# A change to a kernel

A Trainium2 kernel in raw Bass. Each change is traced through the code before it is run; then its result is given, and at the end why.

## The inputs

From the reference program:

~~~python
kernel_name = 'mk_prb_d1_jaxref_r8_880fde'
_drawn_inputs = setup_inputs
def setup_inputs(seed: int=0):
    np.random.seed(seed)
    _w = jnp.asarray
    def _L0_attn_setup():
        import jax, jax.numpy as jnp
        import numpy as np
        N_HEADS = 16
        D_HEAD = 128
        D_MODEL = 256
        MAXLEN = 256
        key = jax.random.key(seed)
        ks = jax.random.split(key, 9)
        b, t = (2, 256)
        hd = N_HEADS * D_HEAD
        init = 0.02
        return {'x': jax.random.normal(ks[0], (b, t, D_MODEL), dtype=jnp.float32), 'Wq': jax.random.normal(ks[1], (D_MODEL, hd), dtype=jnp.float32) * init, 'bq': jnp.zeros((hd,), dtype=jnp.float32), 'Wk': jax.random.normal(ks[2], (D_MODEL, hd), dtype=jnp.float32) * init, 'bk': jnp.zeros((hd,), dtype=jnp.float32), 'Wv': jax.random.normal(ks[3], (D_MODEL, hd), dtype=jnp.float32) * init, 'bv': jnp.zeros((hd,), dtype=jnp.float32), 'Wo': jax.random.normal(ks[4], (hd, D_MODEL), dtype=jnp.float32) * init, 'bo': jnp.zeros((D_MODEL,), dtype=jnp.float32)}
    _L0_attn_in = _L0_attn_setup()
    def _L0_ffn_setup():
        import jax, jax.numpy as jnp
        import numpy as np
        TOPK = 6
        CAP = 128
        ROUTE_SCALE = 1.0
        key = jax.random.key(seed)
        k = jax.random.split(key, 6)
        B, T, C = (2, 256, 256)
        E, H, HS = (64, 32, 64)
        std = 0.01
        return {'x': jax.random.normal(k[0], (B, T, C), jnp.float32), 'w_gate': jax.random.normal(k[1], (C, E), jnp.float32) * std, 'w_shared_up': jax.random.normal(k[2], (C, 2 * HS), jnp.float32) * std, 'w_shared_down': jax.random.normal(k[3], (HS, C), jnp.float32) * std, 'w_up': jax.random.normal(k[4], (E, C, 2 * H), jnp.float32) * std, 'w_down': jax.random.normal(k[5], (E, H, C), jnp.float32) * std}
    _L0_ffn_in = _L0_ffn_setup()
    _d = {'L0_attn_x': _L0_attn_in['x'], 'L0_attn_Wq': _L0_attn_in['Wq'], 'L0_attn_bq': _L0_attn_in['bq'], 'L0_attn_Wk': _L0_attn_in['Wk'], 'L0_attn_bk': _L0_attn_in['bk'], 'L0_attn_Wv': _L0_attn_in['Wv'], 'L0_attn_bv': _L0_attn_in['bv'], 'L0_attn_Wo': _L0_attn_in['Wo'], 'L0_attn_bo': _L0_attn_in['bo'], 'L0_ffn_w_gate': _L0_ffn_in['w_gate'], 'L0_ffn_w_shared_up': _L0_ffn_in['w_shared_up'], 'L0_ffn_w_shared_down': _L0_ffn_in['w_shared_down'], 'L0_ffn_w_up': _L0_ffn_in['w_up'], 'L0_ffn_w_down': _L0_ffn_in['w_down']}
    _x0 = _d['L0_attn_x']
    _d['L0_attn_x'] = jax.random.normal(jax.random.fold_in(jax.random.key(seed), 1), (4, 1024, 256), dtype=_x0.dtype)
    del _x0
    return _d
def setup_inputs(seed=0):
    import zlib
    import numpy as np
    out = dict(_drawn_inputs(seed))
    spreads = {'L0_attn_bq': (0.0, 0.8),
     'L0_attn_bk': (0.0, 0.8),
     'L0_attn_bv': (0.0, 0.1),
     'L0_attn_bo': (0.0, 0.1)}
    factors = {'L0_attn_Wq': 8.0,
     'L0_attn_Wk': 8.0,
     'L0_ffn_w_gate': 8.0,
     'L0_ffn_w_shared_up': 8.0,
     'L0_ffn_w_shared_down': 8.0,
     'L0_ffn_w_up': 8.0,
     'L0_ffn_w_down': 8.0}
    for name, (base, spread) in spreads.items():
        noise = np.random.default_rng([zlib.crc32(name.encode()), seed]).standard_normal(out[name].shape)
        drawn = base * np.exp(spread * noise) if base else spread * noise
        out[name] = jnp.asarray(drawn.astype(out[name].dtype))
    for name, factor in factors.items():
        out[name] = (out[name] * factor).astype(out[name].dtype)
    return out
~~~

## The kernel

This version passes the check below. Parts that the changes do not touch are left out, as marked.

~~~python
from contextlib import ExitStack
import concourse.bass as bass
from concourse import mybir
F32 = mybir.dt.float32
BF16 = mybir.dt.bfloat16
F16 = mybir.dt.float16
RMAX = bass.bass_isa.ReduceOp.max
U32 = mybir.dt.uint32
ALU = mybir.AluOpType
ACT = mybir.ActivationFunctionType
AX = mybir.AxisListType
P = 128
TOPK = 6
CAP = 128
EPS = 1e-5
MASKED = -3.0e38
LOGIT_LOW, LOGIT_HIGH = -104.0, 16.7
XN_BOUND = 16.0
TOP = 15
O_SHIFT = 2.0 ** -10
def causal_attention_with_moe(nc, x, Wq, bq, Wk, bk, Wv, bv, Wo, bo, w_gate, w_sup, w_sdown, w_up, w_down, out):
    B, T, C = x.shape
    HD = Wq.shape[1]
    D = 128
    H = HD // D
    SCALE = float(D) ** -0.5
    KC = C // P
    NT = B * T // P
    TB = T // P
    TPH = T // H
    E = w_gate.shape[1]
    HE = w_down.shape[1]
    HS = w_sdown.shape[0]
    G4 = 4
    NG = NT // G4
    EG = 4
    SLOTS = E * CAP
    assert C == 256 and T == 1024 and H == 16 and E == 64 and EG * HE == P and H * D == HD
    xn_d = nc.dram_tensor("xn_rows", (NT * P, C), F32, kind="Internal").ap()
    xnT_d = nc.dram_tensor("xn_columns", (P, 2, KC, NT * P), F16, kind="Internal").ap()
    routed_d = nc.dram_tensor("routed", (P, NT, C), F32, kind="Internal").ap()
    disp_d = nc.dram_tensor("dispatched", (SLOTS, C), F32, kind="Internal").ap()
    eout_d = nc.dram_tensor("expert_out", (SLOTS + P, C), F32, kind="Internal").ap()
    x_v = x.rearrange("b (t p) c -> p (b t) c", p=P)
    out_v = out.rearrange("b (t p) c -> p (b t) c", p=P)
    with ExitStack() as ctx:
        def sb(name, shape, dt=F32):
            return ctx.enter_context(nc.sbuf_tensor(name, shape, dt))
        def sem(name):
            return ctx.enter_context(nc.semaphore(name))
# ... lines 51 to 53 left out
        ident = sb("ident", [P, P])
# ... lines 55 to 76 left out
        ps_s = ctx.enter_context(nc.psum_tensor("ps_s", [P, 2, 2 * 512], F32))
        ps_t = ctx.enter_context(nc.psum_tensor("ps_t", [P, 2, 512], F32))
        ps_o = ctx.enter_context(nc.psum_tensor("ps_o", [P, 512], F32))
        ps_y = ctx.enter_context(nc.psum_tensor("ps_y", [P, 512], F32))
# ... lines 81 to 123 left out
        max_step = sem("max_step")
        max_ready = sem("max_ready")
        p_ready = sem("p_ready")
        t_done = sem("t_done")
        t_high = sem("t_high")
        t_ready = sem("t_ready")
        o_done = sem("o_done")
        o_high = sem("o_high")
        o_ready = sem("o_ready")
# ... lines 133 to 163 left out
        eo_stored = sem("eo_stored")
# ... lines 165 to 172 left out
        def psb(name, shape, dt=F32):
            return pro.enter_context(nc.sbuf_tensor(name, shape, dt))
# ... lines 175 to 222 left out
        vh = sb("vh", [P, 2, 2, TB * D], F16)
# ... lines 224 to 227 left out
        yscale = sb("yscale", [P, TB])
        tmp = ExitStack()
        prob = tmp.enter_context(nc.sbuf_tensor("prob", [P, 2, T], F32))
        probT = tmp.enter_context(nc.sbuf_tensor("probT", [P, 2, 2, T], F16))
        oT = tmp.enter_context(nc.sbuf_tensor("oT", [P, 2, 2, P], F16))
        oF = tmp.enter_context(nc.sbuf_tensor("oF", [P, 2, P], F32))
        tmp.close()
# ... lines 235 to 241 left out
        eo = sb("eo", [P, 2, EG, C])
        W_IN = 16 * 8
        WSTEPS = 8 + 9 + 7
        T_RING = [("T", 0, 0), ("T", 1, 0), ("T", 2, 0), ("V", 0, 0), ("T", 3, 0), ("V", 1, 0)]
        T_RING += [("T", j, c) for j in range(4, TB) for c in range(2)]
        V_RING = [n for n, (what, _, _) in enumerate(T_RING) if what == "V"]
        RING = len(T_RING)
        def ring_count(i, n, project=True):
            left_out = 0 if project else sum(what == "V" for what, _, _ in T_RING[:n])
            return RING * i + n - left_out + 3
        def bank_count(i, n, project=True):
            m = n - 2
            while not project and m >= 0 and T_RING[m][0] == "V":
                m -= 2
            return RING * i + n + 1 if m < 0 else ring_count(i, m, project)
        S_SLOT = [0, 1, 0, 0, 0, 1, 0, 1]
        block = ctx.enter_context(nc.Block())
        views = [Wq.rearrange("(k p) n -> p k n", p=P), Wk.rearrange("(k p) n -> p k n", p=P),
                 Wv.rearrange("(k p) n -> p k n", p=P), Wo.rearrange("(h d) c -> d h c", d=D)]
        @block.sync
        def _(sp):
            sp.dma_start(resid[:, 0:NT // 2, :], x_v[:, 0:NT // 2, :]).then_inc(x_in, 16)
            sp.dma_start(resid[:, NT // 2:, :], x_v[:, NT // 2:, :]).then_inc(x_in, 16)
            sp.dma_start(w_gs[:, :, 0:E], w_gate.rearrange("(k p) n -> p k n", p=P)).then_inc(w_in, 16)
            sp.dma_start(w_gs[:, :, E:], w_sup.rearrange("(k p) n -> p k n", p=P)).then_inc(w_in, 16)
            for n in range(2):
                sp.dma_start(stg[n].rearrange("p (k n) -> p k n", k=KC), views[n]).then_inc(wload[n], 16)
            for n in range(2):
                sp.dma_start(w_sd[n * HS:(n + 1) * HS, :], w_sdown).then_inc(w_in, 16)
            sp.dma_start(bqT[:], bq.rearrange("(m d) -> d m", d=D)).then_inc(w_in, 16)
            sp.dma_start(bkT[:], bk.rearrange("(m d) -> d m", d=D)).then_inc(w_in, 16)
            sp.dma_start(bvT[:], bv.rearrange("(m d) -> d m", d=D)).then_inc(w_in, 16)
            sp.dma_start(cvec[:], bo.partition_broadcast(P)).then_inc(w_in, 16)
            with sp.Fori(0, NG) as g:
                sp.wait_ge(xn_ready, G4 * g + G4)
                sp.dma_start(xn_d.rearrange("(t p) c -> p t c", p=P)[:, bass.ds(g * G4, G4), :], xn[:]).then_inc(xn_stored, 16)
                sp.wait_ge(xn_low, KC * g + KC)
                for n in range(2):
                    sp.dma_start(xnT_d[:, n, :, bass.ds(g * (G4 * P), G4 * P)], xnth[:, n, :, :]).then_inc(xt_stored, 16)
            sp.wait_ge(const_ready, 1)
            zv = disp_d.rearrange("(n p r) c -> n p (r c)", p=P, r=4)
            for n in range(SLOTS // (4 * P)):
                sp.dma_start(zv[n], zeros[:]).then_inc(zero_stored, 16)
            sp.dma_start(eout_d[SLOTS:SLOTS + P, :], zeros[:, 0:C]).then_inc(zero_stored, 16)
            sp.wait_ge(xt_stored, 32 * NG)
            def load_xT(b):
                if b:
                    sp.wait_ge(t_done, ring_count(H * b - 2, V_RING[1]))
                for n in range(2):
                    sp.dma_start(xT[:, n, :, :], xnT_d[:, n, :, b * T:(b + 1) * T]).then_inc(xT_in, 16)
            sp.wait_ge(route_ready, 2)
            load_xT(0)
            load_xT(1)
            sp.wait_ge(scattered, 16 * TOPK * NT)
            sp.wait_ge(y_added, TB * H + 1)
            rows_v = disp_d.rearrange("(g e p) c -> p g e c", e=EG, p=P)
            up_v = w_up.rearrange("e (k p) n -> p e k n", p=P)
            down_v = w_down.rearrange("(g e) h c -> (e h) g c", e=EG)
            def load_experts(g, first):
                for u in range(2):
                    if not first:
                        sp.wait_ge(et_done, 2 * g + u - 1)
                    sp.dma_start(ex[:, u, :, :], rows_v[:, bass.ds(2 * g + u, 1), :, :].rearrange("p a e c -> p (a e) c")).then_inc(ex_in[u], 16)
                for u in range(2):
                    if not first:
                        sp.wait_ge(eu_done, 2 * g + u - 1)
                    for e in range(EG):
                        sp.dma_start(eup[:, u, e, :, :], up_v[:, bass.ds((2 * g + u) * EG + e, 1), :, :].rearrange("p a k n -> p (a k) n")).then_inc(eup_in[u], 16)
                for u in range(2):
                    if not first:
                        sp.wait_ge(ed_done, 2 * g + u - 1)
                    sp.dma_start(edn[:, u, :], down_v[:, bass.ds(2 * g + u, 1), :].rearrange("p a c -> p (a c)")).then_inc(edn_in[u], 16)
            load_experts(0, True)
            with sp.Fori(1, E // EG // 2) as g:
                load_experts(g, False)
            for b in range(2, B):
                load_xT(b)
        @block.gpsimd
        def _(pool):
            pool.memset(zeros[:], 0.0).then_inc(const_ready, 1)
            pool.memset(ident[:], 0.0).then_inc(fill_ready, 1)
            pool.memset(identb[:], 0.0).then_inc(fill_ready, 1)
            pool.memset(causal[:], 0.0).then_inc(fill_ready, 1)
# ... lines 325 to 418 left out
        def _(pe):
# ... lines 420 to 424 left out
            NGS = E + 2 * HS
# ... lines 426 to 440 left out
            def group(g, before, after):
                pe.wait_ge(xt_ready, KC * g + KC)
                if before:
                    pe.wait_ge(hs_ready, g)
                for t in range(G4):
                    for k in range(KC):
                        mm = pe.matmul(g_ps[t // 2][:, (t % 2) * NGS:(t % 2 + 1) * NGS], xnt[:, k, t * P:(t + 1) * P],
                                       w_gs[:, k, :], start=(k == 0), stop=(k == KC - 1))
                mm.then_inc(g_done, 1)
                if before:
                    shared_down(g - 1, before == 1)
                if after:
                    transpose_x(g + 1)
                pe.wait_ge(hs_ready, g + 1)
                for n in range(2):
                    mm = pe.transpose(ps_t[:, 0, n * P:(n + 1) * P], sh[:, 2 * n:2 * n + 2, :].rearrange("p t h -> p (t h)"), ident[:])
                mm.then_inc(ht_done, 1)
# ... lines 458 to 480 left out
            PASSES = ((0, 0), (0, 1), (1, 0))
            def project_q(i, s, h):
                for m in range(H):
                    if m % (H // 2) == 0:
                        pe.wait_ge(k_ready, 2 * i + 2 * m // H + 1)
                    for n, (a, c) in enumerate(PASSES):
                        for k in range(KC):
                            mm = pe.matmul(ps_s[:, 1, m * TPH:(m + 1) * TPH], wq[:, a, k, m * D:(m + 1) * D],
                                           xT[:, c, k, bass.ds(h * TPH, TPH)], start=(n + k == 0), stop=(n + k == 3))
                    if m % (H // 2) == H // 2 - 1:
                        mm.then_inc(q_done, 1)
# ... lines 492 to 498 left out
            def project_v(h, half, bank):
                for r in range(4):
                    tok = (4 * half + r) * P
                    for n, (a, c) in enumerate(PASSES):
                        for k in range(KC):
                            mm = pe.matmul(ps_t[:, bank, r * D:(r + 1) * D], xT[:, a, k, tok:tok + P],
                                           wv[:, c, k, bass.ds(h * D, D)], start=(n + k == 0), stop=(n + k == 3))
                mm.then_inc(t_done, 1)
            def scores(u, j):
                w = (j + 1) * P
                slot = S_SLOT[j]
                for lo in range(0, w, 512):
                    hi = min(w, lo + 512)
                    for n, (a, c) in enumerate(PASSES):
                        mm = pe.matmul(ps_s[:, slot, lo:hi], qT[:, u, a, j * P:(j + 1) * P], kT[:, u, c, lo:hi],
                                       start=(n == 0), stop=(n == 2 and hi < w))
                pe.matmul(ps_s[:, slot, j * P:w], identb[:], causal[:], start=False, stop=True).then_inc(s_done, 1)
            def transposes(i, j, project):
                pe.wait_ge(p_ready, TB * i + j + 1)
                for n, (what, jj, c) in enumerate(T_RING):
                    if what != "T" or jj != j:
                        continue
                    pe.wait_ge(t_ready, bank_count(i, n, project))
                    for r in range(4 * c, min(4 * c + 4, j + 1)):
                        mm = pe.transpose(ps_t[:, n % 2, (r - 4 * c) * P:(r - 4 * c + 1) * P],
                                          prob[:, j % 2, r * P:(r + 1) * P], ident[:])
                    mm.then_inc(t_done, 1)
            def pv(i, u, j, project):
                last = max(n for n, (what, jj, _) in enumerate(T_RING) if what == "T" and jj == j)
                pe.wait_ge(t_ready, ring_count(i, last, project))
                pe.wait_ge(o_high, TB * i + j + 1)
                for r in range(j + 1):
                    for n, (a, c) in enumerate(PASSES):
                        mm = pe.matmul(ps_o[:, 0:P], vh[:, u, a, r * D:(r + 1) * D], probT[:, j % 2, c, r * P:(r + 1) * P],
                                       start=(r + n == 0), stop=(r == j and n == 2))
                mm.then_inc(o_done, 1)
            def project_y(i, h, j):
                pe.wait_ge(o_ready, TB * i + j + 1)
                pe.wait_ge(y_added, TB * i + j + 1)
                for n, (a, c) in enumerate(PASSES):
                    mm = pe.matmul(ps_y[:, 0:C], oT[:, j % 2, a, :], wo[:, c, bass.ds(h, 1), :].rearrange("p a c -> p (a c)"),
                                   start=(n == 0), stop=(n == 2))
                mm.then_inc(y_done, 1)
            BEFORE = (-2, -1, 0, 2, 3, 1, 4, 5)
            def scores_free(i, j, project):
                if j == 5 and project:
                    pe.wait_ge(qf_ready, 2 * i + 4)
                else:
                    pe.wait_ge(p_ready, TB * i + BEFORE[j] + 1)
            def step(i, u, j, project, ahead, first=False):
                un = 1 - u
                if j < TB - 1:
                    transposes(i, j + 1, project)
                elif ahead:
                    transposes(i + 1, 0, True)
                def next_v(half):
                    pe.wait_ge(t_ready, bank_count(i, V_RING[half]))
                    project_v((i + 1) % H, half, V_RING[half] % 2)
                if project and j == 0:
                    pe.wait_ge(xT_in, 32 * ((i + 1) // H) + 32)
                    pe.wait_ge(p_ready, TB * i + 2)
                    project_k(un, (i + 1) % H)
                if project and j in (1, 2):
                    next_v(j - 1)
                if j < TB - 3:
                    scores_free(i, j + 3, project)
                    scores(u, j + 3)
                elif ahead:
                    if j == TB - 3:
                        pe.wait_ge(q_ready, 2 * i + 4)
                        pe.wait_ge(k_ready, 2 * i + 4)
                    scores_free(i + 1, j + 3 - TB, True)
                    scores(un, j + 3 - TB)
                if project and j == 1:
                    project_q(i + 1, un, (i + 1) % H)
                pv(i, u, j, project)
                if not first:
                    if j:
                        project_y(i, i % H, j - 1)
                    else:
                        project_y(i - 1, (i - 1) % H, TB - 1)
                if j == TB - 1 and not ahead:
                    project_y(i, i % H, j)
            def attention(i0, heads, last):
                def steps(i, u, lo, hi, project=True, ahead=True):
                    for j in range(lo, hi):
                        step(i, u, j, project, ahead)
                step(i0, 0, 0, True, True, first=True)
                with pe.Fori(i0 // 2, (i0 + heads) // 2 - 1) as ip:
                    steps(2 * ip, 0, 1, TB)
                    steps(2 * ip + 1, 1, 0, TB)
                    steps(2 * ip + 2, 0, 0, 1)
                i = i0 + heads - 2
                steps(i, 0, 1, TB)
                steps(i + 1, 1, 0, TB, project=not last, ahead=False)
            def first_scores(i):
# ... lines 595 to 597 left out
                scores(0, 1)
                pe.wait_ge(p_ready, TB * i + 1)
                scores(0, 2)
                transposes(i, 0, True)
            pe.wait_ge(route_ready, 2)
            pe.wait_ge(xT_in, 32)
            pe.wait_ge(wsplit, 4)
# ... lines 605 to 616 left out
            def experts(g, first):
                for u in range(2):
                    n = 2 * g + u
                    pe.wait_ge(ex_in[u], 16 * (g + 1))
                    if not first:
                        pe.wait_ge(eo_a, 2 * g)
                        pe.wait_ge(eo_d, 2 * g)
                    for e in range(EG):
                        for k in range(KC):
                            mm = pe.transpose(ex_ps[u][e // 2][:, ((e % 2) * KC + k) * P:((e % 2) * KC + k + 1) * P],
                                              ex[:, u, e, k * P:(k + 1) * P], ident[:])
                    mm.then_inc(et_done, 1)
                for u in range(2):
                    n = 2 * g + u
                    pe.wait_ge(eup_in[u], 16 * EG * (g + 1))
                    pe.wait_ge(eta_ready, n + 1)
                    pe.wait_ge(etd_ready, n + 1)
                    for e in range(EG):
                        for k in range(KC):
                            mm = pe.matmul(ps_t[:, u, e * 2 * HE:(e + 1) * 2 * HE], exT[:, u, e, k, :], eup[:, u, e, k, :],
                                           start=(k == 0), stop=(k == KC - 1))
                    mm.then_inc(eu_done, 1)
                for u in range(2):
                    n = 2 * g + u
                    pe.wait_ge(eh_ready, n + 1)
                    pe.transpose(h_ps[u][:, 0:P], eh[:, u, :, :].rearrange("p e h -> p (e h)"), ident[:]).then_inc(eht_done, 1)
                for u in range(2):
                    n = 2 * g + u
                    pe.wait_ge(edn_in[u], 16 * (g + 1))
                    pe.wait_ge(eht_ready, 2 * g + 2)
                    for e in range(EG):
                        mm = pe.matmul(out_ps[u][e], ehT[e * HE:(e + 1) * HE, u, :],
                                       edn[e * HE:(e + 1) * HE, u, :], start=True, stop=True)
                    mm.then_inc(ed_done, 1)
# ... lines 651 to 658 left out
        def _(act):
# ... lines 660 to 667 left out
            def copy_xt(g):
                act.wait_ge(xt_done, g + 1)
                for k in range(KC):
                    nc.scalar.copy(xnt[:, k, :], ps_s[:, 0, k * 512:(k + 1) * 512]).then_inc(xt_ready, 1)
            def group(g, before, after):
                if before:
                    act.wait_ge(xt_stored, 32 * g)
                act.wait_ge(xt_ready, KC * g + KC)
                nc.scalar.copy(xnth[:, 0, :, :], xnt[:]).then_inc(xn_high, 1)
                act.wait_ge(z_step, 2 * g + 2)
                for n in range(2):
                    src = ps_s[:, 1, n * 512:n * 512 + 2 * (E + 2 * HS)].rearrange("p (t n) -> p t n", t=2)[:, :, E + HS:]
                    nc.scalar.activation(sg[:, 2 * n:2 * n + 2, :], src, ACT.Exp, scale=-1.0).then_inc(g_exp, 1)
                if after:
                    act.wait_ge(xn_low, KC * g + KC)
                    copy_xt(g + 1)
                act.wait_ge(ht_done, g + 1)
                nc.scalar.copy(hsT[:], ps_t[:, 0, 0:2 * P]).then_inc(ht_ready, 1)
# ... lines 686 to 693 left out
            group(NG - 1, True, False)
            act.wait_ge(z_read, 2 * NG)
            nc.scalar.activation(wexp[:], v8all[:, :, 0:TOPK], ACT.Exp, scale=-1.0).then_inc(logit_exp, 1)
            def softmax_exp(i, j):
                act.wait_ge(max_ready, TB * i + j + 1)
                w = (j + 1) * P
                nc.scalar.activation(prob[:, j % 2, 0:w], ps_s[:, S_SLOT[j], 0:w], ACT.Exp, bias=nmax[:, j:j + 1],
                                     scale=logit_scale[:], accum_out=rsum[:, j:j + 1]).then_inc(p_ready, 1)
            def high_transposed(i, j, project):
                for n, (what, jj, c) in enumerate(T_RING):
                    if what == "T" and jj == j:
                        act.wait_ge(t_done, ring_count(i, n, project))
                        w = min(4, j + 1 - 4 * c) * P
                        nc.scalar.copy(probT[:, j % 2, 0, 4 * c * P:4 * c * P + w], ps_t[:, n % 2, 0:w]).then_inc(t_high, 1)
            def high_k(i, u, h):
                for half in range(2):
                    act.wait_ge(k_done, 2 * i + half + 1)
                    nc.scalar.copy(hold_a[:, 1 + half:2 + half], logit_scale[:])
                    cols = slice(half * 512, (half + 1) * 512)
                    nc.scalar.activation(kT[:, u, 0, cols], ps_s[:, 1, cols], ACT.Identity, bias=bkT[:, bass.ds(h, 1)]).then_inc(k_high, 1)
            def high_q(i, u):
                act.wait_ge(qf_ready, 2 * i + 2)
                nc.scalar.copy(qT[:, u, 0, :], qf[:]).then_inc(q_high, 1)
            def high_v(done, u, half, bank):
                act.wait_ge(t_done, done)
                nc.scalar.copy(vh[:, u, 0, half * 512:(half + 1) * 512], ps_t[:, bank, :]).then_inc(t_high, 1)
            def step(i, u, j, project, ahead, first=False):
                un = 1 - u
                if j < TB - 1:
                    high_transposed(i, j + 1, project)
                elif ahead:
                    high_transposed(i + 1, 0, True)
                if project and j in (1, 2):
                    high_v(ring_count(i, V_RING[j - 1]), un, j - 1, V_RING[j - 1] % 2)
                if project and j == 0:
                    high_k(i + 1, un, (i + 1) % H)
                if j == 1:
                    softmax_exp(i, 4)
                if 3 <= j < TB - 2:
                    softmax_exp(i, j + 2)
                elif j >= TB - 2 and ahead:
                    softmax_exp(i + 1, j + 2 - TB)
                act.wait_ge(o_done, TB * i + j + 1)
                nc.scalar.activation(oT[:, j % 2, 0, :], ps_o[:, 0:P], ACT.Copy, scale=O_SHIFT)
                nc.scalar.activation(oF[:, j % 2, :], ps_o[:, 0:P], ACT.Copy, scale=O_SHIFT).then_inc(o_high, 1)
                if j == 0:
                    softmax_exp(i, 3)
                if j == TB - 1 and ahead:
                    softmax_exp(i + 1, 2)
                if project and j == 1:
                    high_q(i + 1, un)
            def attention(i0, heads, last):
                def steps(i, u, lo, hi, project=True, ahead=True):
                    for j in range(lo, hi):
                        step(i, u, j, project, ahead)
                step(i0, 0, 0, True, True, first=True)
                with act.Fori(i0 // 2, (i0 + heads) // 2 - 1) as ip:
                    steps(2 * ip, 0, 1, TB)
                    steps(2 * ip + 1, 1, 0, TB)
                    steps(2 * ip + 2, 0, 0, 1)
                i = i0 + heads - 2
                steps(i, 0, 1, TB)
                steps(i + 1, 1, 0, TB, project=not last, ahead=False)
            act.wait_ge(wscale_step, WSTEPS)
            nc.scalar.copy(hold_a[:, 0:1], logit_scale[:]).then_inc(o_high, 1)
            high_k(0, 0, 0)
            high_v(1, 0, 0, 0)
            high_v(2, 0, 1, 1)
            high_q(0, 0)
            softmax_exp(0, 0)
            softmax_exp(0, 1)
            high_transposed(0, 0, True)
            softmax_exp(0, 2)
            attention(0, H, False)
            def experts(g, first):
                for u in range(2):
                    n = 2 * g + u
                    act.wait_ge(et_done, n + 1)
                    nc.scalar.copy(exT[:, u, 0:2, :, :].rearrange("p e k s -> p (e k s)"), ps_s[:, u, 0:512]).then_inc(eta_ready, 1)
                for u in range(2):
                    n = 2 * g + u
                    act.wait_ge(eu_done, n + 1)
                    src = ps_t[:, u, 0:EG * 2 * HE].rearrange("p (e n) -> p e n", e=EG)[:, :, 0:HE]
                    nc.scalar.activation(eg[:, u, :, :], src, ACT.Exp, scale=-1.0).then_inc(eg_exp, 1)
                for u in range(2):
                    n = 2 * g + u
                    act.wait_ge(eht_done, n + 1)
                    nc.scalar.copy(ehT[:, u, :], (ps_o, ps_y)[u][:, 0:P]).then_inc(eht_ready, 1)
                for u in range(2):
                    n = 2 * g + u
                    act.wait_ge(ed_done, n + 1)
                    if not first:
                        act.wait_ge(eo_stored, 32 * g)
                    src = ps_t[:, :, 0:C] if u else ps_s[:, 0, :].rearrange("p (e c) -> p e c", e=2)[:, :, 0:C]
                    nc.scalar.copy(eo[:, u, 0:2, :], src).then_inc(eo_a, 1)
                for u in range(2):
                    n = 2 * g + u
                    act.wait_ge(eo_a, n + 1)
                    act.wait_ge(eo_d, n + 1)
                    dst = eout_d[0:SLOTS, :].rearrange("(g e p) c -> p g e c", e=EG, p=P)
                    act.dma_start(dst[:, bass.ds(n, 1), :, :].rearrange("p a e c -> p (a e) c"), eo[:, u, :, :]).then_inc(eo_stored, 16)
            experts(0, True)
            with act.Fori(1, E // EG // 2) as g:
                experts(g, False)
            softmax_exp(H, 0)
            softmax_exp(H, 1)
            high_transposed(H, 0, True)
            softmax_exp(H, 2)
            attention(H, (B - 1) * H, True)
        @block.vector
        def _(dve):
            V = nc.vector
# ... lines 806 to 928 left out
            def step(ins):
                count[0] += 1
                ins.then_inc(route_step, 1)
                dve.wait_ge(route_step, count[0])
# ... lines 933 to 992 left out
            def low_q(i, u, half):
                dve.wait_ge(q_high, i + 1)
                cols = slice(half * 512, (half + 1) * 512)
                V.tensor_tensor(qT[:, u, 1, cols], qf[:, cols], qT[:, u, 0, cols], ALU.subtract).then_inc(q_ready, 1)
            def low_k(i, u, h):
                for half in range(2):
                    dve.wait_ge(k_high, 2 * i + half + 1)
                    cols = slice(half * 512, (half + 1) * 512)
                    V.scalar_tensor_tensor(kT[:, u, 1, cols], ps_s[:, 1, cols], bkT[:, bass.ds(h, 1)], kT[:, u, 0, cols],
                                           ALU.add, ALU.subtract).then_inc(k_ready, 1)
            def low_v(high, u, half, bank):
                dve.wait_ge(t_high, high)
                part_v = slice(half * 512, (half + 1) * 512)
                V.tensor_tensor(vh[:, u, 1, part_v], ps_t[:, bank, :], vh[:, u, 0, part_v], ALU.subtract).then_inc(t_ready, 1)
            def block_max(i, j):
                dve.wait_ge(s_done, TB * i + j + 1)
                V.tensor_reduce(nmax0[:, j:j + 1], ps_s[:, S_SLOT[j], 0:(j + 1) * P], AX.X, ALU.max, negate=True).then_inc(max_step, 1)
                dve.wait_ge(max_step, TB * i + j + 1)
                V.tensor_tensor(nmax[:, j:j + 1], nmax0[:, j:j + 1], logit_scale[:], ALU.mult).then_inc(max_ready, 1)
            def low_transposed(i, j, project):
                for n, (what, jj, c) in enumerate(T_RING):
                    if what == "T" and jj == j:
                        dve.wait_ge(t_high, ring_count(i, n, project))
                        w = min(4, j + 1 - 4 * c) * P
                        cols = slice(4 * c * P, 4 * c * P + w)
                        V.tensor_tensor(probT[:, j % 2, 1, cols], ps_t[:, n % 2, 0:w], probT[:, j % 2, 0, cols],
                                        ALU.subtract).then_inc(t_ready, 1)
            def invert_sum(i, j):
                dve.wait_ge(p_ready, TB * i + j + 1)
                V.reciprocal(rinv[:, j:j + 1], rsum[:, j:j + 1]).then_inc(r_step, 1)
            def scale_of_y(i, j):
                dve.wait_ge(r_step, TB * i + j + 1)
                V.tensor_tensor(yscale[:, j:j + 1], rinv[:, j:j + 1], out_scale[:], ALU.mult).then_inc(r_ready, 1)
            def add_y(i, b, j):
                dve.wait_ge(y_done, TB * i + j + 1)
                dve.wait_ge(r_ready, TB * i + j + 1)
                row = resid[:, bass.ds(b * TB + j, 1), :].rearrange("p a c -> p (a c)")
                V.scalar_tensor_tensor(out=row, in0=ps_y[:, 0:C], scalar=yscale[:, j:j + 1], in1=row,
                                       op0=ALU.mult, op1=ALU.add).then_inc(y_added, 1)
            def step(i, u, j, project, ahead, first=False):
                un = 1 - u
                ib, jb = (i, j - 1) if j else (i - 1, TB - 1)
                if not first:
                    invert_sum(ib, jb)
                if j < TB - 1:
                    low_transposed(i, j + 1, project)
                elif ahead:
                    low_transposed(i + 1, 0, True)
                if not first:
                    scale_of_y(ib, jb)
                if project and j == 0:
                    low_k(i + 1, un, (i + 1) % H)
                if project and j in (1, 2):
                    low_v(ring_count(i, V_RING[j - 1]), un, j - 1, V_RING[j - 1] % 2)
                if j < TB - 3:
                    block_max(i, j + 3)
                elif ahead:
                    block_max(i + 1, j + 3 - TB)
                if project and j == 1:
                    full_q(i + 1)
                dve.wait_ge(o_high, TB * i + j + 2)
                V.tensor_tensor(oT[:, j % 2, 1, :], oF[:, j % 2, :], oT[:, j % 2, 0, :], ALU.subtract).then_inc(o_ready, 1)
                if not first:
                    add_y(ib, ib // H, jb)
                if project and j in (2, 3):
                    low_q(i + 1, un, j - 2)
                if j == TB - 1 and not ahead:
                    invert_sum(i, j)
                    scale_of_y(i, j)
                    add_y(i, i // H, j)
            def attention(i0, heads, last):
                def steps(i, u, lo, hi, project=True, ahead=True):
                    for j in range(lo, hi):
                        step(i, u, j, project, ahead)
                step(i0, 0, 0, True, True, first=True)
                with dve.Fori(i0 // 2, (i0 + heads) // 2 - 1) as ip:
                    steps(2 * ip, 0, 1, TB)
                    steps(2 * ip + 1, 1, 0, TB)
                    steps(2 * ip + 2, 0, 0, 1)
                i = i0 + heads - 2
                steps(i, 0, 1, TB)
                steps(i + 1, 1, 0, TB, project=not last, ahead=False)
# ... lines 1075 to 1080 left out
            block_max(0, 0)
            block_max(0, 1)
            block_max(0, 2)
            low_transposed(0, 0, True)
            attention(0, H, False)
            def experts(g, first):
                for u in range(2):
                    n = 2 * g + u
                    dve.wait_ge(et_done, n + 1)
                    V.tensor_copy(exT[:, u, 2:4, :, :].rearrange("p e k s -> p (e k s)"), ps_s[:, u, 512:1024]).then_inc(etd_ready, 1)
                for u in range(2):
                    n = 2 * g + u
                    up = ps_t[:, u, 0:EG * 2 * HE].rearrange("p (e n) -> p e n", e=EG)
                    dve.wait_ge(eg_exp, n + 1)
                    V.tensor_scalar(eg[:, u], eg[:, u], 1.0, None, ALU.add).then_inc(eh_step, 1)
                    dve.wait_ge(eh_step, 3 * n + 1)
                    V.reciprocal(eh[:, u], eg[:, u]).then_inc(eh_step, 1)
                    dve.wait_ge(eh_step, 3 * n + 2)
                    V.tensor_tensor(eg[:, u], up[:, :, 0:HE], eh[:, u], ALU.mult).then_inc(eh_step, 1)
                    dve.wait_ge(eh_step, 3 * n + 3)
                    V.tensor_tensor(eh[:, u], up[:, :, HE:], eg[:, u], ALU.mult).then_inc(eh_ready, 1)
                for u in range(2):
                    n = 2 * g + u
                    dve.wait_ge(ed_done, n + 1)
                    if not first:
                        dve.wait_ge(eo_stored, 32 * g)
                    if u:
                        V.tensor_copy(eo[:, u, 2, :], ps_o[:, 0:C])
                        V.tensor_copy(eo[:, u, 3, :], ps_y[:, 0:C]).then_inc(eo_d, 1)
                    else:
                        V.tensor_copy(eo[:, u, 2:4, :], ps_s[:, 1, :].rearrange("p (e c) -> p e c", e=2)[:, :, 0:C]).then_inc(eo_d, 1)
# ... lines 1112 to 1114 left out
            block_max(H, 0)
            block_max(H, 1)
            block_max(H, 2)
            low_transposed(H, 0, True)
            attention(H, (B - 1) * H, True)
            dve.wait_ge(routed_in, 16 * B)
            dve.wait_ge(y_added, TB * B * H + 1)
# ... lines 1122 to 1124 left out
_INS = ["L0_attn_x", "L0_attn_Wq", "L0_attn_bq", "L0_attn_Wk", "L0_attn_bk", "L0_attn_Wv", "L0_attn_bv", "L0_attn_Wo",
        "L0_attn_bo", "L0_ffn_w_gate", "L0_ffn_w_shared_up", "L0_ffn_w_shared_down", "L0_ffn_w_up", "L0_ffn_w_down"]
def kernel(**inputs):
# ... lines 1128 to 1133 left out
    for name in _INS:
        a = _np.ascontiguousarray(inputs[name])
        arrays[f"in_{name}_dram"] = a
        args.append(nc.dram_tensor(f"in_{name}_dram", a.shape, _mybir.dt.from_np(a.dtype), kind="ExternalInput").ap())
    shape = inputs["L0_attn_x"].shape
    args.append(nc.dram_tensor("out_0_dram", shape, _mybir.dt.from_np(_np.dtype("float32")), kind="ExternalOutput").ap())
# ... lines 1140 to 1143 left out
~~~

## The check

Each version is built for the chip and then run in the instruction-level simulator with its race detector on. The run must end, and the outputs must be finite and agree with the reference within bounds. A version can fail by a data race, a semaphore race, a deadlock, NaN or inf, wrong values, a read of memory that it has not written, or a refusal by the build. The simulator fills memory that was never written with NaN and refuses most reads of bytes that still belong to an earlier tile.

## Change 1, to the kernel above

~~~diff
--- before.py
+++ after.py
@@ -124,9 +124,12 @@
         max_step = sem("max_step")
         max_ready = sem("max_ready")
         p_ready = sem("p_ready")
-        t_done = sem("t_done")
-        t_high = sem("t_high")
-        t_ready = sem("t_ready")
+        p_high = sem("p_high")
+        p_low = sem("p_low")
+        pT_in = [sem(f"pT_in{n}") for n in range(2)]
+        v_done = sem("v_done")
+        v_high = sem("v_high")
+        v_ready = sem("v_ready")
         o_done = sem("o_done")
         o_high = sem("o_high")
         o_ready = sem("o_ready")
@@ -228,7 +231,8 @@
         yscale = sb("yscale", [P, TB])
         tmp = ExitStack()
         prob = tmp.enter_context(nc.sbuf_tensor("prob", [P, 2, T], F32))
-        probT = tmp.enter_context(nc.sbuf_tensor("probT", [P, 2, 2, T], F16))
+        prob16 = tmp.enter_context(nc.sbuf_tensor("prob16", [P, 2, 2 * T], F16))
+        probT = tmp.enter_context(nc.sbuf_tensor("probT", [P, 2, 2 * TB, P], F16))
         oT = tmp.enter_context(nc.sbuf_tensor("oT", [P, 2, 2, P], F16))
         oF = tmp.enter_context(nc.sbuf_tensor("oF", [P, 2, P], F32))
         tmp.close()
@@ -242,18 +246,6 @@
         eo = sb("eo", [P, 2, EG, C])
         W_IN = 16 * 8
         WSTEPS = 8 + 9 + 7
-        T_RING = [("T", 0, 0), ("T", 1, 0), ("T", 2, 0), ("V", 0, 0), ("T", 3, 0), ("V", 1, 0)]
-        T_RING += [("T", j, c) for j in range(4, TB) for c in range(2)]
-        V_RING = [n for n, (what, _, _) in enumerate(T_RING) if what == "V"]
-        RING = len(T_RING)
-        def ring_count(i, n, project=True):
-            left_out = 0 if project else sum(what == "V" for what, _, _ in T_RING[:n])
-            return RING * i + n - left_out + 3
-        def bank_count(i, n, project=True):
-            m = n - 2
-            while not project and m >= 0 and T_RING[m][0] == "V":
-                m -= 2
-            return RING * i + n + 1 if m < 0 else ring_count(i, m, project)
         S_SLOT = [0, 1, 0, 0, 0, 1, 0, 1]
         block = ctx.enter_context(nc.Block())
         views = [Wq.rearrange("(k p) n -> p k n", p=P), Wk.rearrange("(k p) n -> p k n", p=P),
@@ -286,12 +278,24 @@
             sp.wait_ge(xt_stored, 32 * NG)
             def load_xT(b):
                 if b:
-                    sp.wait_ge(t_done, ring_count(H * b - 2, V_RING[1]))
+                    sp.wait_ge(v_done, 2 * H * b)
                 for n in range(2):
                     sp.dma_start(xT[:, n, :, :], xnT_d[:, n, :, b * T:(b + 1) * T]).then_inc(xT_in, 16)
             sp.wait_ge(route_ready, 2)
             load_xT(0)
+            def transpose_probs(i, first=False):
+                for j in range(TB):
+                    n = TB * i + j
+                    sp.wait_ge(p_low, n + 1)
+                    if not first or j > 1:
+                        sp.wait_ge(o_done, n - 1)
+                    sp.dma_start_transpose(out=probT[:, j % 2, 0:2 * (j + 1), :],
+                                           in_=prob16[:, j % 2, 0:2 * (j + 1) * P]).then_inc(pT_in[j % 2], 16)
+            transpose_probs(0, True)
+            for i in range(1, H - 1):
+                transpose_probs(i)
             load_xT(1)
+            transpose_probs(H - 1)
             sp.wait_ge(scattered, 16 * TOPK * NT)
             sp.wait_ge(y_added, TB * H + 1)
             rows_v = disp_d.rearrange("(g e p) c -> p g e c", e=EG, p=P)
@@ -314,8 +318,12 @@
             load_experts(0, True)
             with sp.Fori(1, E // EG // 2) as g:
                 load_experts(g, False)
-            for b in range(2, B):
-                load_xT(b)
+            for b in range(2, B + 1):
+                for i in range((b - 1) * H, b * H - 1):
+                    transpose_probs(i)
+                if b < B:
+                    load_xT(b)
+                transpose_probs(b * H - 1)
         @block.gpsimd
         def _(pool):
             pool.memset(zeros[:], 0.0).then_inc(const_ready, 1)
@@ -503,7 +511,7 @@
                         for k in range(KC):
                             mm = pe.matmul(ps_t[:, bank, r * D:(r + 1) * D], xT[:, a, k, tok:tok + P],
                                            wv[:, c, k, bass.ds(h * D, D)], start=(n + k == 0), stop=(n + k == 3))
-                mm.then_inc(t_done, 1)
+                mm.then_inc(v_done, 1)
             def scores(u, j):
                 w = (j + 1) * P
                 slot = S_SLOT[j]
@@ -513,23 +521,12 @@
                         mm = pe.matmul(ps_s[:, slot, lo:hi], qT[:, u, a, j * P:(j + 1) * P], kT[:, u, c, lo:hi],
                                        start=(n == 0), stop=(n == 2 and hi < w))
                 pe.matmul(ps_s[:, slot, j * P:w], identb[:], causal[:], start=False, stop=True).then_inc(s_done, 1)
-            def transposes(i, j, project):
-                pe.wait_ge(p_ready, TB * i + j + 1)
-                for n, (what, jj, c) in enumerate(T_RING):
-                    if what != "T" or jj != j:
-                        continue
-                    pe.wait_ge(t_ready, bank_count(i, n, project))
-                    for r in range(4 * c, min(4 * c + 4, j + 1)):
-                        mm = pe.transpose(ps_t[:, n % 2, (r - 4 * c) * P:(r - 4 * c + 1) * P],
-                                          prob[:, j % 2, r * P:(r + 1) * P], ident[:])
-                    mm.then_inc(t_done, 1)
-            def pv(i, u, j, project):
-                last = max(n for n, (what, jj, _) in enumerate(T_RING) if what == "T" and jj == j)
-                pe.wait_ge(t_ready, ring_count(i, last, project))
+            def pv(i, u, j):
+                pe.wait_ge(pT_in[j % 2], 16 * (TB // 2 * i + j // 2 + 1))
                 pe.wait_ge(o_high, TB * i + j + 1)
                 for r in range(j + 1):
                     for n, (a, c) in enumerate(PASSES):
-                        mm = pe.matmul(ps_o[:, 0:P], vh[:, u, a, r * D:(r + 1) * D], probT[:, j % 2, c, r * P:(r + 1) * P],
+                        mm = pe.matmul(ps_o[:, 0:P], vh[:, u, a, r * D:(r + 1) * D], probT[:, j % 2, c * (j + 1) + r, :],
                                        start=(r + n == 0), stop=(r == j and n == 2))
                 mm.then_inc(o_done, 1)
             def project_y(i, h, j):
@@ -547,13 +544,9 @@
                     pe.wait_ge(p_ready, TB * i + BEFORE[j] + 1)
             def step(i, u, j, project, ahead, first=False):
                 un = 1 - u
-                if j < TB - 1:
-                    transposes(i, j + 1, project)
-                elif ahead:
-                    transposes(i + 1, 0, True)
                 def next_v(half):
-                    pe.wait_ge(t_ready, bank_count(i, V_RING[half]))
-                    project_v((i + 1) % H, half, V_RING[half] % 2)
+                    pe.wait_ge(v_ready, 2 * i + half + 1)
+                    project_v((i + 1) % H, half, half)
                 if project and j == 0:
                     pe.wait_ge(xT_in, 32 * ((i + 1) // H) + 32)
                     pe.wait_ge(p_ready, TB * i + 2)
@@ -571,7 +564,7 @@
                     scores(un, j + 3 - TB)
                 if project and j == 1:
                     project_q(i + 1, un, (i + 1) % H)
-                pv(i, u, j, project)
+                pv(i, u, j)
                 if not first:
                     if j:
                         project_y(i, i % H, j - 1)
@@ -598,7 +591,6 @@
                 scores(0, 1)
                 pe.wait_ge(p_ready, TB * i + 1)
                 scores(0, 2)
-                transposes(i, 0, True)
             pe.wait_ge(route_ready, 2)
             pe.wait_ge(xT_in, 32)
             pe.wait_ge(wsplit, 4)
@@ -694,17 +686,19 @@
             group(NG - 1, True, False)
             act.wait_ge(z_read, 2 * NG)
             nc.scalar.activation(wexp[:], v8all[:, :, 0:TOPK], ACT.Exp, scale=-1.0).then_inc(logit_exp, 1)
-            def softmax_exp(i, j):
+            def softmax_exp(i, j, first=False):
                 act.wait_ge(max_ready, TB * i + j + 1)
+                if not (first and j < 2):
+                    act.wait_ge(p_low, TB * i + j - 1)
                 w = (j + 1) * P
                 nc.scalar.activation(prob[:, j % 2, 0:w], ps_s[:, S_SLOT[j], 0:w], ACT.Exp, bias=nmax[:, j:j + 1],
                                      scale=logit_scale[:], accum_out=rsum[:, j:j + 1]).then_inc(p_ready, 1)
-            def high_transposed(i, j, project):
-                for n, (what, jj, c) in enumerate(T_RING):
-                    if what == "T" and jj == j:
-                        act.wait_ge(t_done, ring_count(i, n, project))
-                        w = min(4, j + 1 - 4 * c) * P
-                        nc.scalar.copy(probT[:, j % 2, 0, 4 * c * P:4 * c * P + w], ps_t[:, n % 2, 0:w]).then_inc(t_high, 1)
+            def high_p(i, j, first=False):
+                act.wait_ge(p_ready, TB * i + j + 1)
+                if not (first and j < 2):
+                    act.wait_ge(pT_in[j % 2], 16 * (TB // 2 * i + j // 2))
+                w = (j + 1) * P
+                nc.scalar.copy(prob16[:, j % 2, 0:w], prob[:, j % 2, 0:w]).then_inc(p_high, 1)
             def high_k(i, u, h):
                 for half in range(2):
                     act.wait_ge(k_done, 2 * i + half + 1)
@@ -715,16 +709,12 @@
                 act.wait_ge(qf_ready, 2 * i + 2)
                 nc.scalar.copy(qT[:, u, 0, :], qf[:]).then_inc(q_high, 1)
             def high_v(done, u, half, bank):
-                act.wait_ge(t_done, done)
-                nc.scalar.copy(vh[:, u, 0, half * 512:(half + 1) * 512], ps_t[:, bank, :]).then_inc(t_high, 1)
+                act.wait_ge(v_done, done)
+                nc.scalar.copy(vh[:, u, 0, half * 512:(half + 1) * 512], ps_t[:, bank, :]).then_inc(v_high, 1)
             def step(i, u, j, project, ahead, first=False):
                 un = 1 - u
-                if j < TB - 1:
-                    high_transposed(i, j + 1, project)
-                elif ahead:
-                    high_transposed(i + 1, 0, True)
                 if project and j in (1, 2):
-                    high_v(ring_count(i, V_RING[j - 1]), un, j - 1, V_RING[j - 1] % 2)
+                    high_v(2 * i + j + 2, un, j - 1, j - 1)
                 if project and j == 0:
                     high_k(i + 1, un, (i + 1) % H)
                 if j == 1:
@@ -736,10 +726,18 @@
                 act.wait_ge(o_done, TB * i + j + 1)
                 nc.scalar.activation(oT[:, j % 2, 0, :], ps_o[:, 0:P], ACT.Copy, scale=O_SHIFT)
                 nc.scalar.activation(oF[:, j % 2, :], ps_o[:, 0:P], ACT.Copy, scale=O_SHIFT).then_inc(o_high, 1)
+                if j == 1:
+                    high_p(i, 4)
+                if 3 <= j < TB - 2:
+                    high_p(i, j + 2)
+                elif j >= TB - 2 and ahead:
+                    high_p(i + 1, j + 2 - TB)
                 if j == 0:
                     softmax_exp(i, 3)
+                    high_p(i, 3)
                 if j == TB - 1 and ahead:
                     softmax_exp(i + 1, 2)
+                    high_p(i + 1, 2)
                 if project and j == 1:
                     high_q(i + 1, un)
             def attention(i0, heads, last):
@@ -760,10 +758,12 @@
             high_v(1, 0, 0, 0)
             high_v(2, 0, 1, 1)
             high_q(0, 0)
-            softmax_exp(0, 0)
-            softmax_exp(0, 1)
-            high_transposed(0, 0, True)
+            softmax_exp(0, 0, True)
+            softmax_exp(0, 1, True)
+            high_p(0, 0, True)
+            high_p(0, 1, True)
             softmax_exp(0, 2)
+            high_p(0, 2)
             attention(0, H, False)
             def experts(g, first):
                 for u in range(2):
@@ -795,10 +795,13 @@
             experts(0, True)
             with act.Fori(1, E // EG // 2) as g:
                 experts(g, False)
+            act.wait_ge(eo_stored, 16 * E // EG)
             softmax_exp(H, 0)
             softmax_exp(H, 1)
-            high_transposed(H, 0, True)
+            high_p(H, 0)
+            high_p(H, 1)
             softmax_exp(H, 2)
+            high_p(H, 2)
             attention(H, (B - 1) * H, True)
         @block.vector
         def _(dve):
@@ -1001,22 +1004,19 @@
                     V.scalar_tensor_tensor(kT[:, u, 1, cols], ps_s[:, 1, cols], bkT[:, bass.ds(h, 1)], kT[:, u, 0, cols],
                                            ALU.add, ALU.subtract).then_inc(k_ready, 1)
             def low_v(high, u, half, bank):
-                dve.wait_ge(t_high, high)
+                dve.wait_ge(v_high, high)
                 part_v = slice(half * 512, (half + 1) * 512)
-                V.tensor_tensor(vh[:, u, 1, part_v], ps_t[:, bank, :], vh[:, u, 0, part_v], ALU.subtract).then_inc(t_ready, 1)
+                V.tensor_tensor(vh[:, u, 1, part_v], ps_t[:, bank, :], vh[:, u, 0, part_v], ALU.subtract).then_inc(v_ready, 1)
             def block_max(i, j):
                 dve.wait_ge(s_done, TB * i + j + 1)
                 V.tensor_reduce(nmax0[:, j:j + 1], ps_s[:, S_SLOT[j], 0:(j + 1) * P], AX.X, ALU.max, negate=True).then_inc(max_step, 1)
                 dve.wait_ge(max_step, TB * i + j + 1)
                 V.tensor_tensor(nmax[:, j:j + 1], nmax0[:, j:j + 1], logit_scale[:], ALU.mult).then_inc(max_ready, 1)
-            def low_transposed(i, j, project):
-                for n, (what, jj, c) in enumerate(T_RING):
-                    if what == "T" and jj == j:
-                        dve.wait_ge(t_high, ring_count(i, n, project))
-                        w = min(4, j + 1 - 4 * c) * P
-                        cols = slice(4 * c * P, 4 * c * P + w)
-                        V.tensor_tensor(probT[:, j % 2, 1, cols], ps_t[:, n % 2, 0:w], probT[:, j % 2, 0, cols],
-                                        ALU.subtract).then_inc(t_ready, 1)
+            def low_p(i, j):
+                dve.wait_ge(p_high, TB * i + j + 1)
+                w = (j + 1) * P
+                V.tensor_tensor(prob16[:, j % 2, w:2 * w], prob[:, j % 2, 0:w], prob16[:, j % 2, 0:w],
+                                ALU.subtract).then_inc(p_low, 1)
             def invert_sum(i, j):
                 dve.wait_ge(p_ready, TB * i + j + 1)
                 V.reciprocal(rinv[:, j:j + 1], rsum[:, j:j + 1]).then_inc(r_step, 1)
@@ -1034,16 +1034,12 @@
                 ib, jb = (i, j - 1) if j else (i - 1, TB - 1)
                 if not first:
                     invert_sum(ib, jb)
-                if j < TB - 1:
-                    low_transposed(i, j + 1, project)
-                elif ahead:
-                    low_transposed(i + 1, 0, True)
                 if not first:
                     scale_of_y(ib, jb)
                 if project and j == 0:
                     low_k(i + 1, un, (i + 1) % H)
                 if project and j in (1, 2):
-                    low_v(ring_count(i, V_RING[j - 1]), un, j - 1, V_RING[j - 1] % 2)
+                    low_v(2 * i + j + 2, un, j - 1, j - 1)
                 if j < TB - 3:
                     block_max(i, j + 3)
                 elif ahead:
@@ -1054,6 +1050,16 @@
                 V.tensor_tensor(oT[:, j % 2, 1, :], oF[:, j % 2, :], oT[:, j % 2, 0, :], ALU.subtract).then_inc(o_ready, 1)
                 if not first:
                     add_y(ib, ib // H, jb)
+                if j == 0:
+                    low_p(i, 3)
+                elif j == 1:
+                    low_p(i, 4)
+                elif 3 <= j < TB - 2:
+                    low_p(i, j + 2)
+                elif j >= TB - 2 and ahead:
+                    low_p(i + 1, j + 2 - TB)
+                    if j == TB - 1:
+                        low_p(i + 1, 2)
                 if project and j in (2, 3):
                     low_q(i + 1, un, j - 2)
                 if j == TB - 1 and not ahead:
@@ -1081,7 +1087,9 @@
             block_max(0, 0)
             block_max(0, 1)
             block_max(0, 2)
-            low_transposed(0, 0, True)
+            low_p(0, 0)
+            low_p(0, 1)
+            low_p(0, 2)
             attention(0, H, False)
             def experts(g, first):
                 for u in range(2):
@@ -1115,7 +1123,9 @@
             block_max(H, 0)
             block_max(H, 1)
             block_max(H, 2)
-            low_transposed(H, 0, True)
+            low_p(H, 0)
+            low_p(H, 1)
+            low_p(H, 2)
             attention(H, (B - 1) * H, True)
             dve.wait_ge(routed_in, 16 * B)
             dve.wait_ge(y_added, TB * B * H + 1)
~~~

### Trace

1. The diff, in order.
 - t_done, t_high and t_ready go. p_high, p_low, pT_in[0..1], v_done, v_high and v_ready come in.
 - prob16 [P, 2, 2T] F16 is new. probT becomes [P, 2, 2TB, P] F16.
 - T_RING, ring_count and bank_count go.
 - SP: load_xT waits on v_done; transpose_probs issues DMA transposes prob16 -> probT; SP's order changes.
 - PE: transposes() goes; pv waits on pT_in and indexes block c*(j+1)+r; next_v uses bank = half of ps_t.
 - ACT: softmax_exp gains a p_low wait; high_p replaces high_transposed; high_v counts 2i+j+2; an eo_stored wait is added.
 - DVE: low_p replaces low_transposed, placed after add_y; low_v is recounted.

2. Space and aliasing. prob is 8 KiB, prob16 2*2048*2 = 8 KiB, probT 2*16*128*2 = 8 KiB, oT and oF 1 KiB each: 26 KiB against 18 before. `tmp.close()` lets the expert buffers reuse this space: eo is 8 KiB, and ex, exT, eup, edn and others lie in omitted lines, so the total cannot be formed. By their indexing, in F32, ex 8, exT 8, eup 4, edn 2 and eo 8 already make 30 KiB, so the peak probably does not move.
 Can an attention write land on eo while its store reads it? All 16 stores add 16, so `act.wait_ge(eo_stored, 16 * E // EG)` waits for 256, all of them. Later DVE and SP writes follow through p_high and p_low. The other expert buffers were read by PE (`eg` by DVE) before ed_done, which ACT and DVE waited for. In the other direction, `sp.wait_ge(y_added, TB * H + 1)` puts expert loads after pv(15,7), hence after the last transpose.
 The prologue buffers may also share this address range. Their lines, and the Pool work running beside attention, are left out; nothing printed shows a conflict.

3. Is the transpose legal and is its layout right? Source and destination are SBUF, F16, 128 partitions, blocks of 256 bytes, issued from SP. The Trainium skill's DMA page requires HWDGE, a 2-byte dtype, an SBUF destination, a partition dim that is a multiple of 16 and 32-byte alignment; all hold. It warns about two transposing streams; only SP transposes in the printed lines. For j = 2, w = 384: high halves are columns 0:384, low 384:768, six blocks. pv reads c*3+r, so high is 0..2 and low 3..5. For j = 7, 2w = 2048 and 16 blocks fill the slot. Each out block is [key, query], the orientation PE transposes gave before. The builder's signature for the 3-D output is not visible; the shapes agree with a blockwise transpose.

4. prob and prob16 reuse, with n = 8i+j. softmax n writes prob[j%2] after p_low >= n-1, meaning low_p through n-2; low_p n-2 waited for p_high, so high_p n-2 has also read. high_p waits for its own p_ready. It overwrites prob16 after pT_in[j%2] >= 16*(4i + j//2): for n = 3 that is 16, transpose 1; for n = 128 it is 1024, all earlier even ones. low_p writes w:2w and reads 0:w, disjoint, after p_high n+1. Its write on the same slot is also behind that transpose, through high_p.

5. probT reuse and the DMA semaphore. SP waits `p_low, n + 1` and `o_done, n - 1`: pv n-2 is finished. pv n-2 waited for transpose n-2, so each pT_in has at most one DMA in flight. This matters because the skill's DMA page says two DMAs sharing a semaphore can fill each other's count. pv(0,0) waits 16, pv(0,7) 64, pv(63,7) 16*(252+3+1) = 4096; four transposes per parity per head give exactly that. The first two skips touch fresh slots.

6. V ordering. pv used to wait on t_ready, which covered vh too. Is that lost? low_v for head i+1 runs in DVE steps 1 and 2 of head i; low_p(i+1,0) runs in step 6 on the same strict FIFO, and its p_low leads to the transpose and pT_in that pv waits for. low_v itself waited for v_high from ACT. For head 0, low_v stands in omitted DVE lines before block_max. Counts: for i = 0, j = 1 the projection is v_done 3 = 2i+j+2; j = 2 gives 4. next_v waits v_ready 1 and then 2 for banks 0 and 1, the preceding head's reads. vh[un] was last read by pv(i-1,7), and ACT has passed o_done for (i,0). After experts, PE reaches next_v behind p_ready from ACT and max_ready from DVE, both following the expert reads of ps_t.

7. Removed PE waits. transposes() also waited on p_ready. Score-slot reuse does not need it: scores_free waits BEFORE (2 for j=3, 3 for 4, 4 for 6, 5 for 7), j=5 uses qf_ready or 1, and project_k has its own p_ready wait. oT reuse still follows project_y n-2, which precedes pv n on PE.

8. Deadlock at the start. ACT: softmax 0, 1; high_p 0, 1; softmax 2 needs max_ready 3 and p_low 1. DVE does block_max 0, 1, 2 and then low_p 0; block_max 2 needs scores(0,2), released by p_ready 1. high_p 2 needs transpose 0, which SP can issue at p_low 1. No cycle.

9. Middle steps. ACT step 3's softmax 5 needs low_p 3, issued in DVE step 0. Step 4 needs low_p 4, from DVE step 1; step 5 needs low_p 5, from step 3; step 6 needs low_p 6, from step 4; step 7 needs low_p 7, from step 5. At the end of step 7, softmax(i+1,2) needs low_p(i+1,0), from DVE step 6, whose p_high follows pv(i,6). high_p(i+1,2) needs transpose (i+1,0), needing only pv(i,6). DVE step 7 then does low_p(i+1,1) and (i+1,2), in ACT's order. softmax 3 comes after pv(i,0), needing low_p(i,1). low_p(i,3) in DVE step 0 follows high_p 3, and add_y before it gets y_done from PE after pv(i,0). Every chain goes backward.

10. SP order at batch edges. After head 14's transposes load_xT(1) waits v_done 32, which head 15's V reaches in step (14,2), after its K and Q projections. Transposes of head 15 come next; project_k at (15,0) waits xT_in 64, already issued. For b = 2, heads 16..30, then v_done 64, then 31; b = 4 loads nothing and ends with 63. Batch 0 finishes before experts, so the expert loads do not block a transpose.
 The final head has ahead=False: ACT and DVE both omit next-head low and high work, and counts end at 512.

11. Values: the high and low halves are rounded before the transpose instead of after it; the numbers are identical.

12. Weighing. No fault follows from printed lines. The riskiest access is the SP transpose writing probT while PE may still read it, closed by `sp.wait_ge(o_done, n - 1)`. The remaining doubts are the builder's acceptance of the 3-D transpose output and the omitted prologue aliasing, as a possible race. The forecast is a pass.

Verdict before the run: it passes the check (chance of passing: 72 in 100).

### Result

The version passed the check. It also gave the right result on a Trainium2 chip.

## Why change 1 passed

A near version failed with a data race:

~~~text
RaceCondition: Single-core race (core 0)
WRITE(oF) without proper synchronization with prior op READ(eo) that updates eo_stored to 240, but this WRITE only waited on eo_stored >= 224. The prior op is SDMA packets on HWDGE queue of Activation (qActDynamicHW) engines 0,1,2,3,4,5,6,7,8,9,10,11,12,13,14,15 (#14 on engine 0).
[cut]
~~~

From that version to this one:

~~~diff
--- before.py
+++ after.py
@@ -796,4 +796,5 @@
             with act.Fori(1, E // EG // 2) as g:
                 experts(g, False)
+            act.wait_ge(eo_stored, 16 * E // EG)
             softmax_exp(H, 0)
             softmax_exp(H, 1)
~~~

The place where it could most easily break is the first attention write over `eo` after the experts. `tmp.close()` returns the space of `prob`, `prob16`, `probT`, `oT` and `oF`, and `eo` takes some of it; the message confirms that `oF` and `eo` share bytes. ACT stores `eo` by DMA, 16 stores of 16 each, 256 in all. The last loop trip, g = 7, waits only `act.wait_ge(eo_stored, 32 * g)`, which is 224. Stores n = 14 and 15 (counts 240 and 256) may still be reading when ACT writes `oF`; issue on ACT's own queue does not complete a DMA. That is the near version's message exactly: a read that takes `eo_stored` to 240, a write that waited for 224.

`act.wait_ge(eo_stored, 16 * E // EG)` waits for 256, so every store has landed. Later writes on SP and DVE follow through `p_high` and `p_low`. The rule that only the full count shows a DMA to be complete comes from the Trainium skill's DMA page; the overlap comes from the message.

The kernel before the change had no such wait. There `oF` began 17 KiB into the temporary block; with `prob16` it begins at 25 KiB. Likely `oF` missed `eo` before; the addresses are not printed.

The trace in hindsight. Step 2 decided it: it asked whether an attention write could land on `eo` during its store, and closed it with the 256 count, the line the near version lacks.

Step 9 is false in "needing only pv(i,6)": transpose (i+1,0) also waits `p_low, n + 1`, which is 8(i+1)+1. DVE step 6 supplies it, so the no-deadlock finding stands.

Step 12 ranks `probT` reuse as riskiest; the near run shows the break at `oF` and `eo`.

Step 2's "probably does not move" and step 6's place for head 0's `low_v` rested on left-out lines. The result settles that the build accepts the 3-D transpose output, that space suffices, and that no prologue aliasing race shows; the chip result was also right.

To carry over. When a new buffer shifts temporaries in space shared with a later phase, recheck which buffers now overlap, and require the full DMA count, last stores included, before the first write over a store's source.
